# A change to a kernel

A Trainium2 kernel in raw Bass. Each change is traced through the code before it is run; then its result is given, and at the end why.

## The inputs

The reference program's inputs, by name, type and shape:

~~~text
x: float32 [64, 32, 256]
itok_B_1_198: int32 [64]
itok_B_0_7: int32 [64]
itok_B_0_6: int32 [64]
itok_B_0_15: int32 [64]
L0_cond_weights: float32 [200, 32, 32]
L0_attn_Wq: float32 [2048, 256]
L0_attn_Wk: float32 [2048, 256]
L0_attn_Wv: float32 [2048, 256]
L0_attn_Wg: float32 [2048, 256]
L0_attn_Wo: float32 [256, 2048]
L0_attn_Ws1: float32 [16, 256]
L0_attn_Ws2: float32 [1024, 16]
L0_attn_bs2: float32 [1024]
L0_attn_g_norm_weight: float32 [128]
L0_cond2_Wg: float32 [256, 1024]
L0_cond2_Wu: float32 [256, 1024]
L0_cond2_Wd: float32 [1024, 256]
L0_cond2_Ag: float32 [8, 256, 16]
L0_cond2_Bg: float32 [8, 16, 1024]
L0_cond2_Au: float32 [8, 256, 16]
L0_cond2_Bu: float32 [8, 16, 1024]
L0_cond2_Ad: float32 [8, 1024, 16]
L0_cond2_Bd: float32 [8, 16, 256]
L0_ffn_w1: float32 [682, 256]
L0_ffn_w3: float32 [682, 256]
L0_ffn_w2: float32 [256, 682]
L1_cond_W: float32 [256, 256]
L1_cond_A: float32 [8, 16, 256]
L1_cond_Bm: float32 [8, 256, 16]
L1_cond_scalings: float32 [8]
L1_attn_W_qkv: float32 [256, 768]
L1_attn_b_qkv: float32 [768]
L1_attn_W_dense: float32 [256, 256]
L1_attn_b_dense: float32 [256]
L1_cond2_W: float32 [16, 256, 256]
L1_cond2_b: float32 [16, 256]
L1_ffn_w_gate_up: float32 [1408, 256]
L1_ffn_w_down: float32 [256, 704]
~~~

## The kernel

This version passes the check below. Parts that the changes do not touch are left out, as marked.

~~~python
from contextlib import ExitStack
import concourse.bass as bass
from concourse import mybir
from concourse.bass import ds
F32 = mybir.dt.float32
F32R = mybir.dt.float32r
BF16 = mybir.dt.bfloat16
I32 = mybir.dt.int32
ALU = mybir.AluOpType
ACT = mybir.ActivationFunctionType
AX = mybir.AxisListType
P = 128
B, T, D = 64, 32, 256
BPG = P // T
G = B // BPG
KD = D // P
H0, DK, M0 = 16, 128, 64
HQ = 4
NQ = H0 // HQ
QW = HQ * DK
SW = HQ * M0
RS = 16
RQ = 32
RW = 3 * RQ
STEPS = NQ * G
SLICE = KD * 4 * QW // G
RING = 2
PARTS = 4
# ... lines 29 to 39 stand in the diff
        QUAD = 4
        TOK = QUAD * P
        LAST = STEPS - 1
        hs_hi = sb("hs_hi", [P, KD, G * P], F32R)
        hs_lo = sb("hs_lo", [P, KD, G * P], F32R)
        uT = sb("uT", [RW, G * P], F32R)
        w_raw = sb("w_raw", [P, RING, SLICE])
        w_hi = sb("w_hi", [P, 2, WIDE], F32R)
        w_lo = sb("w_lo", [P, 2, WIDE], F32R)
        w_o = sb("w_o", [P, 2, HQ, D])
# ... lines 50 to 52 left out
        w_s2 = sb("w_s2", [RW, H0 * M0], F32R)
        gn_col = sb("gn_col", [P, 1])
        cosb = sb("cosb", [P, TOK])
# ... lines 56 to 64 stand in the diff
        w_raw0 = [flat[:, 8 * TOK + j * PART:8 * TOK + (j + 1) * PART] for j in range(PARTS)]
        t1c, t1s, t2c, t2s = [sb(n, [P, TOK]) for n in ("t1c", "t1s", "t2c", "t2s")]
        v_s = sb("v_s", [P, 2, QW])
        gs = sb("gs", [P, 2, QW])
# ... lines 69 to 72 left out
        masked = sb("masked", [P, QW])
# ... lines 74 to 78 left out
        sme = sb("sme", [P, HQ])
        pT_s = sb("pT_s", [P, SW])
        sq = sb("sq", [P, QW])
        ms = sb("ms", [P, HQ])
        mse = sb("mse", [P, HQ])
        mhalf = sb("mhalf", [P, HQ])
        rstd = sb("rstd", [P, HQ])
        og = sb("og", [P, QW])
        ogT_s = sb("ogT_s", [P, QW])
        PJ = [psum(f"PJ{i}", [P, QW]) for i in range(2)]
        TA = psum("TA", [P, QW])
        TB = psum("TB", [P, QW])
        AW = psum("AW", [P, QW])
# ... lines 92 to 103 stand in the diff
        def pairs(ap):
# ... lines 105 to 109 left out
        def turn_of(j):
            q = j // QUAD
# ... lines 112 to 126 stand in the diff
        uT_ev = sem("uT_ev")
        consts = sem("consts")
        wo_scaled = sem("wo_scaled")
        w0_in = [sem(f"w0_in{j}") for j in range(PARTS)]
        w_next = [sem("w_next_even"), sem("w_next_odd")]
        w_first, w_second = sem("w_first"), sem("w_second")
        x1_mm, x2_mm, v_mm, g_mm = sem("x1_mm"), sem("x2_mm"), sem("v_mm"), sem("g_mm")
        x1_cos, x1_sin, x2_cos, x2_sin, qk_add = [sem(n) for n in "x1_cos x1_sin x2_cos x2_sin qk_add".split()]
        s_mm, cum_mm = sem("s_mm"), sem("cum_mm")
        esT_tr, pT_tr, ogT_tr = [sem(n) for n in ("esT_tr", "pT_tr", "ogT_tr")]
        esT_ev, pT_ev, ogT_ev = [sem(n) for n in ("esT_ev", "pT_ev", "ogT_ev")]
        v_ev = sem("v_ev")
        s_clip, s_exp, z_rec = sem("s_clip"), sem("s_exp"), sem("z_rec")
        a_mm, a_mask = sem("a_mm"), sem("a_mask")
        ok_mm, ok_z, ok_min, ok_exp = [sem(n) for n in ("ok_mm", "ok_z", "ok_min", "ok_exp")]
        p_sum, p_eps, p_z = sem("p_sum"), sem("p_eps"), sem("p_z")
        w2_mm, w2_mask = sem("w2_mm"), sem("w2_mask")
        o_mm, o_sq, o_ms, o_eps, o_rstd, o_gate, o_norm = [
            sem(n) for n in ("o_mm", "o_sq", "o_ms", "o_eps", "o_rstd", "o_gate", "o_norm")]
# ... lines 146 to 172 stand in the diff
            sp.dma_start(w_o[:, :, :, :].rearrange("p s h d -> p (s h) d"), wo[:, 0:2 * HQ, :]).then_inc(wo_in, 16)
            for n in range(LEAD, STEPS):
                m = (n - WO_AT) // G
                if n % G == WO_AT % G and 2 <= m < NQ:
                    sp.wait_ge(y_mm, (m - 1) * G)
                    sp.dma_start(w_o[:, m % 2, :, :], wo[:, m * HQ:(m + 1) * HQ, :]).then_inc(wo_in, 16)
                if n >= G + RING:
                    sp.wait_ge(w_second, n - G - RING + 2)
                sp.dma_start(w_raw[:, n % RING, :], w_slices[n, :, :]).then_inc(w_next[n % RING], 16)
# ... lines 182 to 188 stand in the diff
                slot, cols = n // G % 2, slice(n % G * SLICE, (n % G + 1) * SLICE)
                pool.wait_ge(w_first, n - G + PARTS + 1)
                pool.tensor_tensor(w_lo[:, slot, cols], w_raw[:, n % RING, :], w_hi[:, slot, cols].bitcast(F32),
                                   ALU.subtract).then_inc(w_second, 1)
            def rotate(j):
                q, _, kind, pair, _ = turn_of(j)
                to = turned[:, q % 2, kind, pair, :, :]
# ... lines 196 to 203 stand in the diff
                pool.wait_ge(o_rstd, i + 1)
# ... lines 205 to 211 stand in the diff
            m.then_inc(w_second, 1)
            for j in range(QUAD):
                rotate(j)
            split(G)
            pool.wait_ge(ld, 16 * LOADS)
# ... lines 217 to 222 left out
            for i in range(STEPS):
# ... lines 224 to 233 left out
                if i % G == 12 and 2 <= m < NQ:
                    pool.wait_ge(wo_in, 16 * m)
                    scale_out(m)
# ... lines 237 to 267 stand in the diff
                for n, (c, w, h) in list(enumerate(terms))[part]:
                    a = (kind * KD + c) * QW + (pair * 2 + half) * P
                    m = pe.matmul(banks_of(j)[half][:, :], w[:, slot, a:a + P], h[:, c, toks],
                                  start=(n == 0), stop=(n == len(terms) - 1))
                if part.stop is None:
                    m.then_inc(done, 1)
# ... lines 274 to 281 left out
            def x1(i):
# ... lines 283 to 289 stand in the diff
                if j < TURNS:
                    if part.start == 0:
                        pe.wait_ge(g_silu, i + 1)
                    quarter(j, 1, x2_mm, part)
            def proj_v(i, part):
                if part.start == 0:
                    pe.wait_ge(x1_sin, min(QUAD + i, TURNS))
                    pe.wait_ge(v_ev, i)
                    pe.wait_ge(w_second, i // G * G + 1)
                project(i, 2, PJ[0], v_mm, part)
            def proj_g(i, part):
                if part.start == 0:
                    pe.wait_ge(x2_sin, min(QUAD + i, TURNS))
                    pe.wait_ge(g_silu, i)
                project(i, 3, PJ[1], g_mm, part)
            def slots(i):
                pe.wait_ge(z_rec, i * 2)
                n = i // G
                pe.matmul(SC[:, 0:SW], uT[:, i % G * P:(i % G + 1) * P], w_s2[:, n * SW:(n + 1) * SW],
                          start=True, stop=True).then_inc(s_mm, 1)
            def running(i):
                pe.wait_ge(s_exp, i + 1)
                pe.matmul(SC[:, SW:2 * SW], m01[:, :], es[:, :], start=True, stop=True).then_inc(cum_mm, 1)
# ... lines 313 to 315 left out
                m.then_inc(done, 1)
# ... lines 317 to 322 stand in the diff
                pe.wait_ge(qk_add, QUAD * (q + 1))
                pe.wait_ge(w2_mask, i)
                for a in range(2):
                    for s in range(2):
                        for e in range(2):
                            rows = slice(e * M0, (e + 1) * M0)
                            m = pe.matmul([AW, TA][e][:, a * P:(a + 1) * P], turned[rows, q % 2, 1, a, s, toks],
                                          turned[rows, q % 2, 0, a, s, toks], start=(s == 0), stop=(s == 1))
# ... lines 331 to 337 stand in the diff
                m.then_inc(ok_mm, 1)
            def turn_og(i):
# ... lines 340 to 351 stand in the diff
                pe.wait_ge(p_z, i + 1)
                turn(TA, exz, SW // P, pT_tr)
# ... lines 354 to 359 stand in the diff
                m.then_inc(w2_mm, 1)
            def values(i):
# ... lines 362 to 380 stand in the diff
            slots(0)
            proj_v(0, A)
            proj_g(0, A)
            pe.wait_ge(ld, 16 * LOADS)
            running(0)
# ... lines 386 to 415 stand in the diff
                act.wait_ge(ready, n)
                act.activation(out_, in_, ACT.Copy).then_inc(done, 1)
            def v_out(i):
                copy(v_s[:, i % 2, :], PJ[0][:, :], v_mm, i + 1, v_ev)
# ... lines 420 to 422 left out
            def esT_out(i):
                act.wait_ge(w2_mm, i)
                copy(esT_s[:, :], TB[:, 0:SW], esT_tr, i + 1, esT_ev)
# ... lines 426 to 429 left out
            def split(n):
                slot, cols = n // G % 2, slice(n % G * SLICE, (n % G + 1) * SLICE)
                act.wait_ge(w_next[n % RING], 16 * ((n - G) // RING + 1))
                act.activation(w_hi[:, slot, cols], w_raw[:, n % RING, :], ACT.Copy).then_inc(w_first, 1)
            for j in range(PARTS):
# ... lines 435 to 472 stand in the diff
                for h in range(HQ):
                    cols = slice(h * M0, (h + 1) * M0)
# ... lines 475 to 503 stand in the diff
                dve.tensor_tensor(hs_lo[:, :, cols].rearrange("p c (g r) -> p g c r", g=2),
# ... lines 505 to 532 stand in the diff
                dve.tensor_scalar(sclip[:, :], SC[:, 0:SW], CLAMP, -CLAMP, ALU.min, ALU.max).then_inc(s_clip, 1)
            def z(i, half):
                dve.wait_ge(cum_mm, i + 1)
                dve.wait_ge(p_z, i)
                cols = slice(half * SW // 2, (half + 1) * SW // 2)
                dve.reciprocal(enz[:, cols], SC[:, SW:2 * SW][:, cols]).then_inc(z_rec, 1)
            def silu(i):
                dve.wait_ge(g_tanh, i + 1)
                dve.scalar_tensor_tensor(out=gs[:, i % 2, :], in0=gs[:, i % 2, :], scalar=1.0, in1=PJ[1][:, :],
# ... lines 542 to 573 stand in the diff
                dve.scalar_tensor_tensor(out=ok[:, :], in0=OE[:, 0:SW], scalar=-1.0, in1=enz[:, :],
# ... lines 575 to 608 stand in the diff
    FC = F // P
    W = 512
    RG = W // P
# ... lines 612 to 619 left out
        sb, psum, sem = k.tools(ctx)
        def split(name, shape):
            return sb(name + "_hi", shape, F32R), sb(name + "_lo", shape, F32R)
# ... lines 623 to 629 left out
        ones = sb("ones", [P, P])
        idx_i, idx_f = sb("idx2_i", [P, B], I32), sb("idx2_f", [P, B])
        hot = sb("hot2", [P, B])
# ... lines 633 to 642 left out
        bank = [psum(f"m{i}", [P, W]) for i in range(8)]
# ... lines 644 to 649 left out
        following_in, ad_mm, h_last, f_last, ug_mask = [
            sem("m0_" + n) for n in "following_in ad_mm h_last f_last ug_mask".split()]
        w_in = [sem(f"m0_w_in{n}") for n in range(6)]
        w_first, w_second, w_late = sem("m0_w_first"), sem("m0_w_second"), sem("m0_w_late")
# ... lines 654 to 705 left out
            def u_low(i):
                pool.wait_ge(u_first, i + 1)
                pool.tensor_tensor(ug_p[1][:, :], ugm[:, :], ug_p[0][:, :].bitcast(F32), ALU.subtract)
                pool.tensor_tensor(uu_p[1][:, :], uum[:, :], uu_p[0][:, :].bitcast(F32), ALU.subtract).then_inc(u_second, 1)
# ... lines 710 to 1009 left out
def weights1(sb, raw, idx, wc, aa, bm, scal, wqkv, bqkv, wden, bden, cneg, rcos, rsin):
    at, flat = [0], raw[:, :, :].rearrange("p s n -> p (s n)")
    def take(*shape, rows=P):
        width = shape[0] * shape[1] if len(shape) == 2 else shape[0]
        ap = flat[0:rows, at[0]:at[0] + width]
# ... lines 1015 to 1023 stand in the diff
    idx_i, wc_s, aa_s, bm_s, scal_s, wqkv_s, bqkv_s, wden_s, bden_s, cneg_s, rcos_s, rsin_s = here
# ... lines 1025 to 1031 stand in the diff
        r1, r2 = sb("r1", [P, 2 * NH, 4]), sb("r2", [P, 2 * NH, 4])
        v = sb("v3", [P, 2, D])
# ... lines 1034 to 1037 left out
        o, oT = sb("o3", [P, D]), sb("oT3", [P, KD, P])
        S = psum("S3", [P, 4, 512])
        A = psum("A3", [P, 512])
# ... lines 1041 to 1050 stand in the diff
            "w_in wq_abs wq_scale wq_rec wq_rnd wq_int").split()]
        PREP = G - last.R2 - last.R1
# ... lines 1053 to 1059 left out
        def _(sp):
            for to, of in last.loads[:2]:
                sp.dma_start(to, of).then_inc(w_in, 16)
            for to, of in last.loads[2:]:
                sp.dma_start(to, of).then_inc(following_in, 16)
            sp.wait_ge(following_in, 16 * (len(last.loads) - 2))
            for g in range(last.AHEAD):
                last.gather(sp, g, following_in)
# ... lines 1068 to 1074 stand in the diff
                rot = qk[:, :, 0:4]
                swapped = rot.rearrange("p h (s d) -> p h s d", s=2)[:, :, ::-1, :]
                cos = rcos_s[:, :].unsqueeze(1).to_broadcast([P, 2 * NH, 4])
                sin = rsin_s[:, :].rearrange("p (s d) -> p s d", s=2).unsqueeze(1).to_broadcast([P, 2 * NH, 2, 2])
                pool.tensor_tensor(r1[:, :, :], rot, cos, ALU.mult).then_inc(r_cos, 1)
                pool.tensor_tensor(r2[:, :, :].rearrange("p h (s d) -> p h s d", s=2), swapped, sin, ALU.mult).then_inc(r_sin, 1)
# ... lines 1081 to 1088 stand in the diff
            pool.tensor_scalar(last.hot[:, :], last.idx_f[:, :], last.slot[:, 0:1], None, ALU.is_equal).then_inc(e_hot, 1)
            pool.tensor_copy(last.be_s[:, :], last.be_raw[:, :]).then_inc(e_bias, 1)
            pool.wait_ge(e_hot, 1)
            pool.tensor_copy(last.hot_t[:, :, :], last.hot[:, :].unsqueeze(2).to_broadcast([last.BR, B, T])).then_inc(e_hot, 1)
            low = slice(last.LOW, last.BR)
            pool.wait_ge(e_hot, 2)
            pool.wait_ge(e_bias, 1)
# ... lines 1096 to 1102 stand in the diff
                for c in range(KD):
                    m = pe.transpose(A[:, c * P:(c + 1) * P], x_st[:, c * P:(c + 1) * P], k.ident[:, :])
                m.then_inc(xT_tr, 1)
# ... lines 1106 to 1149 left out
            def scores(g):
                for a in range(4):
                    for b in range(BPG):
                        for r in range(4):
                            m = score(a, r, b)
                m.then_inc(s_mm, 1)
            def values(g, e):
                for n in range(NH):
                    h = 4 * (n % 4) + n // 4
                    for b in range(BPG):
                        rows = slice(b * T, (b + 1) * T)
                        m = pe.matmul(O[rows, h * HD:(h + 1) * HD], eT[rows, n, :], v[rows, e, h * HD:(h + 1) * HD],
                                      start=True, stop=True, tile_position=(b * T, b * T))
                m.then_inc(o_mm, 1)
            def turn_o(g):
                pe.wait_ge(o_nrm, g + 1)
                for c in range(KD):
                    m = pe.transpose(O[:, c * P:(c + 1) * P], o[:, c * P:(c + 1) * P], k.ident[:, :])
                m.then_inc(oT_tr, 1)
# ... lines 1169 to 1176 stand in the diff
                    turn_o(g - 1)
# ... lines 1178 to 1257 left out
        def _(dve):
# ... lines 1259 to 1263 left out
            def heads(ap):
                return ap.rearrange("p (h d) -> p h d", d=HD)
# ... lines 1266 to 1272 left out
            def v_out(g):
                dve.wait_ge(v_mm, g + 1)
                dve.tensor_tensor(v[:, g % 2, :], A[:, 0:D], bqkv_s[:, 2 * D:3 * D], ALU.add).then_inc(v_add, 1)
# ... lines 1276 to 1293 left out
            def o_out(g):
                dve.wait_ge(o_mm, g + 1)
                dve.wait_ge(s_rec, g + 1)
                dve.tensor_tensor(heads(o[:, :]), heads(O[:, 0:D]), rs[:, :].unsqueeze(2).to_broadcast([P, NH, HD]),
# ... lines 1298 to 1303 stand in the diff
                (w, am, sc, rc), n = chunk(g)
                dve.wait_ge(w_in, 32)
                dve.tensor_reduce(am, w, AX.X, ALU.max, apply_absolute_value=True).then_inc(wq_abs, 1)
# ... lines 1307 to 1345 left out
RND = 12582912.0
# ... lines 1347 to 1352 left out
        self.idx_i, self.idx_f = sb("idx4_i", [self.BR, B], I32), sb("idx4_f", [self.BR, B])
        self.slot, self.hot = sb("slot4", [self.BR, 1]), sb("hot4", [self.BR, B])
# ... lines 1355 to 1374 left out
        sb, psum, sem = k.tools(ctx)
# ... lines 1376 to 1379 left out
        dg, ones, sw2 = sb("dg4", [P, R2, P]), sb("ones4", [P, P]), sb("sw2", [P, D])
# ... lines 1381 to 1424 left out
            def square(g):
                pool.wait_ge(y_sc, g + 1)
                s = row[:, g % 4, 1:2]
                pool.tensor_tensor(row[:, g % 4, 3:4], s, s, ALU.mult).then_inc(y_sq, 1)
# ... lines 1429 to 1652 left out
def build(nc, a, out):
    with ExitStack() as whole:
        made = []
        def tools(ctx):
            def sb(name, shape, dt=F32):
                return ctx.enter_context(nc.sbuf_tensor(name, shape, dt))
            def psum(name, shape, dt=F32):
                return ctx.enter_context(nc.psum_tensor(name, shape, dt))
            def sem(name):
                made.append(nc.alloc_semaphore(name=name))
                return made[-1]
# ... lines 1664 to 1670 left out
        sb, _, sem = tools(whole)
        k.ident = sb("ident", [P, P])
        k.pcol = sb("pcol", [P, 1])
        k.prow = sb("prow", [P, 1])
        xres = sb("xres", [P, G, D])
# ... lines 1676 to 1687 left out
        mlp0(nc, k, xres, raw, loads1, *[a[n] for n in MLP0])
        last = Last(sb, *[a[n] for n in MLP1])
# ... lines 1690 to 1696 stand in the diff
def layout(i):
    import numpy as np
    def rows(a, n=P):
# ... lines 1700 to 1733 left out
def constants():
# ... lines 1735 to 1743 left out
    turn0 = np.tile((np.arange(T, dtype=np.float32)[:, None] * inv0[None].astype(np.float32)).T, (2, QW // T))
# ... lines 1745 to 1751 stand in the diff
        "mask_scale": seen * np.float32(DK ** -0.5), "mask01": seen,
        "cneg": np.tile(later, (BPG, 1)), "rcos1": cos1, "rsin1": sin1,
# ... lines 1754 to 1768 left out
~~~

## The check

Each version is built for the chip and then run in the instruction-level simulator with its race detector on. The run must end, and the outputs must be finite and agree with the reference within bounds. A version can fail by a data race, a semaphore race, a deadlock, NaN or inf, wrong values, a read of memory that it has not written, or a refusal by the build. The simulator fills memory that was never written with NaN and refuses most reads of bytes that still belong to an earlier tile.

## Change 1, to the kernel above

~~~diff
--- before.py
+++ after.py
@@ -29,11 +29,10 @@
 LEAD = G + 1
 CLAMP = 32.0
 RMS_EPS = 1e-5
-def attention0(nc, k, xres, x, cond, wcond, w_slices, wo, ws1, ws2b, gnorm, rope_cos, rope_sin, maskA, mask01):
+def attention0(nc, k, xres, x, cond, wcond, w_slices, wo, ws1, ws2b, ucol, gnorm, rope_cos, rope_sin, maskA, mask01):
     with ExitStack() as ctx:
         sb, psum, sem = k.tools(ctx)
         ident = k.ident
-        NW = -(-wcond.shape[0] // P)
         TW = T * T
         WIDE = KD * 4 * QW
         PART = WIDE // PARTS
@@ -56,9 +55,8 @@
         sinb = sb("sinb", [P, TOK])
         mA = sb("mA", [P, P])
         m01 = sb("m01", [P, P])
-        idx_i = sb("idx_i", [P, B], I32)
-        idx_f = sb("idx_f", [P, NW, B])
-        hot = sb("hot", [P, NW, B])
+        idx_i = sb("idx_i", [B, 1], I32)
+        u_col = sb("u_col", [RW, 1])
         turned = sb("turned", [P, 2, 2, 2, 2, TOK])
         flat = turned[:, :, :, :, :, :].rearrange("p b n a s t -> p (b n a s t)")
         bd = flat[:, 0:G * P].rearrange("p (g r) -> p g r", g=G)
@@ -92,12 +90,9 @@
         SC = psum("SC", [P, QW])
         OE = psum("OE", [P, QW])
         OO = psum("OO", [P, QW])
-        assert NW == 2 and TW == 2 * QW
-        last = wcond.shape[0] - P
-        gs_flat = gs[:, :, :].rearrange("p s n -> p (s n)")
-        table = [[gs_flat[:, 0:QW], gs_flat[:, QW:TW]], [t1c[0:last, :], t1s[0:last, :]]]
+        chosen = v_s[0:B, :, :].rearrange("p s n -> p (s n)")
         s2_raw = [t2c[0:RW, :], t2s[0:RW, :]]
-        chosen = [masked[0:B, :], og[0:B, :]]
+        products = [(t1c, t1s, t2c, t2s), (masked, og, sq, ogT_s)]
         scratch = nc.dram_tensor("chosen_rows", (B, TW), F32, kind="Internal").ap()
         def heads(ap, n=HQ):
             return ap.rearrange("p (h d) -> p h d", h=n)
@@ -112,15 +107,16 @@
             kind, pair = j % QUAD // 2, j % 2
             return q, q // QUAD % 2, kind, pair, slice(q % QUAD * TOK, (q % QUAD + 1) * TOK)
         def banks_of(j):
-            return (PJ[0], PJ[1]) if j >= QUAD or j % 2 == 0 else (OE, OO)
+            return (PJ[0], PJ[1]) if j >= QUAD or j % 2 == 0 else (TA, TB)
+        def products_of(j):
+            return products[0 if j >= QUAD else j % 2]
         WO_AT = 4 + RING
         TURNS = QUAD * (STEPS // QUAD)
         ld = sem("ld")
         x_in = sem("x_in")
-        table_in, idx_in, idx_cast, idx_cut, hot_set = [sem(n) for n in "table_in idx_in idx_cast idx_cut hot_set".split()]
-        row_mm, row_ev, row_out, bd_in, wo_in = [sem(n) for n in "row_mm row_ev row_out bd_in wo_in".split()]
-        bd_zero = sem("bd_zero")
-        u_ones, u_high, s2_in, s2_first, s2_second = [sem(n) for n in "u_ones u_high s2_in s2_first s2_second".split()]
+        idx_in, row_in, row_out, bd_zero, bd_in, wo_in = [sem(n) for n in "idx_in row_in row_out bd_zero bd_in wo_in".split()]
+        u_high, s2_in, s2_first, s2_second = [sem(n) for n in "u_high s2_in s2_first s2_second".split()]
+        w0_second, x_more = sem("w0_second"), sem("x_more")
         s1_in, s1_first, s1_second = [sem(n) for n in "s1_in s1_first s1_second".split()]
         hsT_mm, hs_first, hs_second = sem("hsT_mm"), sem("hs_first"), sem("hs_second")
         uT_mm = sem("uT_mm")
@@ -146,27 +142,24 @@
         g_tanh, g_silu = sem("g_tanh"), sem("g_silu")
         y_mm, y_add = sem("y_mm"), sem("y_add")
         block = ctx.enter_context(nc.Block())
-        LOADS = 5
+        LOADS = 6
         @block.sync
         def _(sp):
-            sp.dma_start(idx_i[:, :], cond.partition_broadcast(P)).then_inc(idx_in, 16)
-            rows = wcond.rearrange("w a c -> w (a c)")
-            for c in range(NW):
-                for h in range(2):
-                    n = int(table[c][h].shape[0])
-                    sp.dma_start(table[c][h], rows[c * P:c * P + n, h * QW:(h + 1) * QW]).then_inc(table_in, 16)
+            sp.dma_start(idx_i[:, :], cond.unsqueeze(1)).then_inc(idx_in, 16)
+            xg = x.rearrange("(g p) d -> p g d", p=P)
             sp.dma_start(w_s1[:, :, :], ws1).then_inc(s1_in, 16)
-            sp.dma_start(xres[:, :, :], x.rearrange("(g p) d -> p g d", p=P)).then_inc(x_in, 16)
-            sp.wait_ge(row_ev, 2)
             for h in range(2):
-                sp.dma_start(scratch[:, h * QW:(h + 1) * QW], chosen[h]).then_inc(row_out, 16)
-            sp.wait_ge(row_out, 32)
+                sp.dma_start(s2_raw[h], ws2b[:, h * QW:(h + 1) * QW]).then_inc(s2_in, 16)
+            sp.dma_start(xres[:, 0:G // 2, :], xg[:, 0:G // 2, :]).then_inc(x_in, 16)
+            sp.dma_start(xres[:, G // 2:G, :], xg[:, G // 2:G, :]).then_inc(x_more, 16)
+            sp.wait_ge(row_in, 16)
+            sp.dma_start(scratch, chosen).then_inc(row_out, 16)
+            sp.wait_ge(row_out, 16)
             sp.wait_ge(bd_zero, 1)
             for b in range(BPG):
                 blk = slice(b * T, (b + 1) * T)
                 sp.dma_start(bd[blk, :, blk], scratch.rearrange("(g b) (a c) -> b a g c", b=BPG, a=T)[b]).then_inc(bd_in, 16)
-            for h in range(2):
-                sp.dma_start(s2_raw[h], ws2b[:, h * QW:(h + 1) * QW]).then_inc(s2_in, 16)
+            sp.dma_start(u_col[:, :], ucol).then_inc(ld, 16)
             for to, of in ((cosb, rope_cos), (sinb, rope_sin), (mA, maskA), (m01, mask01), (gn_col, gnorm)):
                 sp.dma_start(to[:, :], of).then_inc(ld, 16)
             sp.dma_start(w_raw[:, G % RING, :], w_slices[G, :, :]).then_inc(w_next[G % RING], 16)
@@ -182,7 +175,9 @@
         @block.gpsimd
         def _(pool):
             pool.memset(bd, 0.0).then_inc(bd_zero, 1)
-            pool.memset(uT[:, :].bitcast(F32), 1.0).then_inc(u_ones, 1)
+            pool.wait_ge(idx_in, 16)
+            pool.indirect_dma_start(chosen, None, wcond.rearrange("w a c -> w (a c)"),
+                                    bass.IndirectOffsetOnAxis(ap=idx_i[:, 0:1], axis=0)).then_inc(row_in, 16)
             pool.memset(mhalf[:, :], -0.5).then_inc(consts, 1)
             pool.wait_ge(consts, 1)
             def split(n):
@@ -196,8 +191,9 @@
                 if q >= 2:
                     pool.wait_ge(a_mm, QUAD * (q - 1))
                 pool.wait_ge(x2_sin, j + 1)
-                pool.tensor_tensor(to[:, 0, :], t1c[:, :], t2s[:, :], ALU.subtract)
-                pool.tensor_tensor(to[:, 1, :], t2c[:, :], t1s[:, :], ALU.add).then_inc(qk_add, 1)
+                x1c, x1s, x2c, x2s = products_of(j)
+                pool.tensor_tensor(to[:, 0, :], x1c[:, :], x2s[:, :], ALU.subtract)
+                pool.tensor_tensor(to[:, 1, :], x2c[:, :], x1s[:, :], ALU.add).then_inc(qk_add, 1)
             def norm(i):
                 pool.wait_ge(o_eps, i + 1)
                 pool.tensor_tensor(rstd[:, :], mse[:, :], mhalf[:, :], ALU.pow).then_inc(o_rstd, 1)
@@ -205,7 +201,7 @@
                 pool.wait_ge(o_gate, i + 1)
                 pool.tensor_tensor(heads(og[:, :]), heads(og[:, :]),
                                    rstd[:, :].unsqueeze(2).to_broadcast([P, HQ, DK]), ALU.mult).then_inc(o_norm, 1)
-            for j in range(PARTS):
+            for j in range(PARTS // 2, PARTS):
                 cols = slice(j * PART, (j + 1) * PART)
                 pool.wait_ge(w_first, j + 1)
                 m = pool.tensor_tensor(w_lo[:, 0, cols], w_raw0[j], w_hi[:, 0, cols].bitcast(F32), ALU.subtract)
@@ -237,31 +233,26 @@
             norm(LAST)
         @block.tensor
         def _(pe):
-            pe.wait_ge(table_in, 16 * 2 * NW)
-            pe.wait_ge(hot_set, 1)
-            for h in range(2):
-                for c in range(NW):
-                    n = int(table[c][h].shape[0])
-                    m = pe.matmul([OE, OO][h][0:B, :], hot[0:n, c, :], table[c][h], start=(c == 0), stop=(c == NW - 1))
-                m.then_inc(row_mm, 1)
             banks = (PJ[0], PJ[1], TA, TB, AW, SC, OE, OO)
             pe.wait_ge(x_in, 16)
-            pe.wait_ge(row_ev, 2)
             pe.wait_ge(bd_in, 16 * BPG)
             for g in range(G):
+                if g == G // 2:
+                    pe.wait_ge(x_more, 16)
                 for c in range(KD):
                     m = pe.matmul(banks[g // 2][:, (g % 2 * KD + c) * P:(g % 2 * KD + c + 1) * P],
                                   xres[:, g, c * P:(c + 1) * P], bd[:, g, :], start=True, stop=True)
                 if g % 2:
                     m.then_inc(hsT_mm, 1)
-            pe.wait_ge(s1_second, 1)
-            for n in range(4):
-                pe.wait_ge(hs_second, max(2 * n + 2, (3, 4, 5, 6)[n]))
+            def low_rank():
+                pe.wait_ge(s1_second, 1)
                 terms = [(c, w, h) for c in range(KD) for w, h in ((s1_hi, hs_hi), (s1_hi, hs_lo), (s1_lo, hs_hi))]
-                for j, (c, w, h) in enumerate(terms):
-                    m = pe.matmul([TA, TB, AW, SC][n][0:RW, :], w[:, c, :], h[:, c, n * 512:(n + 1) * 512],
-                                  start=(j == 0), stop=(j == len(terms) - 1))
-                m.then_inc(uT_mm, 1)
+                for n, bank in enumerate((AW, SC, OE, OO)):
+                    pe.wait_ge(hs_second, n + 5)
+                    for j, (c, w, h) in enumerate(terms):
+                        m = pe.matmul(bank[0:RW, :], w[:, c, :], h[:, c, n * 512:(n + 1) * 512],
+                                      start=(j == 0), stop=(j == len(terms) - 1))
+                    m.then_inc(uT_mm, 1)
             def quarter(j, half, done, part=slice(0, None)):
                 _, slot, kind, pair, toks = turn_of(j)
                 terms = [(c, w, h) for c in range(KD) for w, h in ((w_hi, hs_hi), (w_hi, hs_lo), (w_lo, hs_hi))]
@@ -283,7 +274,8 @@
                 j = QUAD + i
                 if j < TURNS:
                     pe.wait_ge(v_ev, i + 1)
-                    pe.wait_ge(w_second, max(1, j // G * G + 1 - G // 2))
+                    if j >= G:
+                        pe.wait_ge(w_second, j // G * G + 1 - G // 2)
                     quarter(j, 0, x1_mm)
             def x2(i, part):
                 j = QUAD + i
@@ -317,6 +309,7 @@
             def turn_es(i):
                 pe.wait_ge(s_exp, i + 1)
                 pe.wait_ge(ogT_ev, i - 1) if i >= 2 else None
+                pe.wait_ge(qk_add, QUAD) if i == 0 else None
                 turn(TB, es, SW // P, esT_tr)
             def scores(i):
                 q, toks = i // QUAD, slice(i % QUAD * P, (i % QUAD + 1) * P)
@@ -331,7 +324,7 @@
                 m.then_inc(a_mm, 1)
             def slot_scores(i):
                 pe.wait_ge(a_mask, i + 1)
-                pe.wait_ge(y_add, i - 1) if i >= 2 else None
+                pe.wait_ge(ok_z, i)
                 for h in range(HQ):
                     m = pe.matmul(OE[:, h * M0:(h + 1) * M0], masked[:, h * P:(h + 1) * P], es[:, h * M0:(h + 1) * M0],
                                   start=True, stop=True)
@@ -340,12 +333,12 @@
                 pe.wait_ge(esT_ev, min(i + 2, STEPS))
                 pe.wait_ge(o_norm, i + 1)
                 turn(TB, og, HQ, ogT_tr)
-            def heads_out(i, oks):
+            def heads_out(i):
                 pe.wait_ge(ogT_ev, i + 1)
-                pe.wait_ge(ok_z, oks)
+                pe.wait_ge(a_mask, min(i + 3, STEPS))
                 pe.wait_ge(wo_scaled, i // G + 1)
                 for h in range(HQ):
-                    m = pe.matmul(OE[:, 0:D], ogT_s[:, h * P:(h + 1) * P], w_o[:, i // G % 2, h, :],
+                    m = pe.matmul(AW[:, 2 * P:2 * P + D], ogT_s[:, h * P:(h + 1) * P], w_o[:, i // G % 2, h, :],
                                   start=(h == 0), stop=(h == HQ - 1))
                 m.then_inc(y_mm, 1)
             def turn_p(i):
@@ -354,6 +347,7 @@
             def slot_weights(i):
                 pe.wait_ge(pT_ev, i + 1)
                 pe.wait_ge(esT_ev, i + 1)
+                pe.wait_ge(y_add, i - 1) if i >= 2 else None
                 for h in range(HQ):
                     rows, col = slice(h % 2 * M0, (h % 2 + 1) * M0), slice(h // 2 * P, (h // 2 + 1) * P)
                     m = pe.matmul([AW, TA][h % 2][:, col], esT_s[rows, col], pT_s[rows, col], start=True, stop=True)
@@ -362,19 +356,22 @@
                 pe.wait_ge(w2_mask, i + 1)
                 pe.wait_ge(v_ev, i + 1)
                 pe.wait_ge(o_gate, i)
+                pe.wait_ge(o_sq, i)
                 for h in range(HQ):
                     m = pe.matmul(OO[:, h * P:(h + 1) * P], masked[:, h * P:(h + 1) * P], v_s[:, i % 2, h * P:(h + 1) * P],
                                   start=True, stop=True)
                 m.then_inc(o_mm, 1)
-            A, Z = slice(0, None), None
-            pe.wait_ge(w_second, 1)
-            pe.wait_ge(hs_second, G // 2)
-            for j in range(QUAD):
-                if j >= 2:
-                    pe.wait_ge(x1_sin, j - 1)
+            A = slice(0, None)
+            pe.wait_ge(w0_second, PARTS // 2)
+            pe.wait_ge(hs_second, 4)
+            for j in range(2):
                 quarter(j, 0, x1_mm)
-                if j >= 2:
-                    pe.wait_ge(x2_sin, j - 1)
+                quarter(j, 1, x2_mm)
+            low_rank()
+            for j in range(2, QUAD):
+                pe.wait_ge(x1_sin, j - 1)
+                quarter(j, 0, x1_mm)
+                pe.wait_ge(x2_sin, j - 1)
                 quarter(j, 1, x2_mm)
             pe.wait_ge(uT_ev, 4)
             pe.wait_ge(s2_second, 2)
@@ -386,30 +383,31 @@
             turn_es(0)
             for i in range(STEPS):
                 more = i < LAST
+                if i >= 1:
+                    values(i - 1)
+                scores(i)
                 x1(i)
-                scores(i)
-                x2(i, slice(0, 4))
+                if more:
+                    slots(i + 1)
                 slot_scores(i)
-                x2(i, slice(4, None))
+                if i >= 2:
+                    heads_out(i - 2)
+                x2(i, A)
+                turn_p(i)
+                if more:
+                    running(i + 1)
                 if i >= 1:
                     turn_og(i - 1)
                 if more:
-                    proj_v(i + 1, slice(0, 3))
-                    slots(i + 1)
-                    proj_v(i + 1, slice(3, None))
-                if i >= 1:
-                    heads_out(i - 1, i + 1)
-                turn_p(i)
-                if more:
-                    running(i + 1)
-                    proj_g(i + 1, slice(0, 3))
+                    proj_v(i + 1, A)
                 slot_weights(i)
                 if more:
-                    proj_g(i + 1, slice(3, None))
                     turn_es(i + 1)
-                values(i)
+                    proj_g(i + 1, A)
+            values(LAST)
+            heads_out(LAST - 1)
             turn_og(LAST)
-            heads_out(LAST, STEPS)
+            heads_out(LAST)
         @block.scalar
         def _(act):
             def copy(out_, in_, ready, n, done):
@@ -435,38 +433,44 @@
                 part = slice(j * G // PARTS, (j + 1) * G // PARTS)
                 act.dma_start(w_raw0[j].rearrange("p (g n) -> p g n", n=SLICE),
                               w_slices[part, :, :].rearrange("g p n -> p g n")).then_inc(w0_in[j], 16)
-            for h in range(2):
-                act.wait_ge(row_mm, h + 1)
-                act.activation(chosen[h], [OE, OO][h][0:B, :], ACT.Copy).then_inc(row_ev, 1)
             act.wait_ge(s1_in, 16)
             act.activation(s1_hi[:, :, :], w_s1[:, :, :], ACT.Copy).then_inc(s1_first, 1)
-            for j in range(PARTS):
+            act.wait_ge(s2_in, 32)
+            for h in range(2):
+                act.activation(w_s2[:, h * QW:(h + 1) * QW], s2_raw[h], ACT.Copy).then_inc(s2_first, 1)
+            def w_high(j):
                 act.wait_ge(w0_in[j], 16)
-                act.activation(w_hi[:, 0, j * PART:(j + 1) * PART], w_raw0[j],
-                               ACT.Copy).then_inc(w_first, 1)
+                act.activation(w_hi[:, 0, j * PART:(j + 1) * PART], w_raw0[j], ACT.Copy).then_inc(w_first, 1)
+            w_high(0)
+            w_high(1)
             for n, bank in enumerate((PJ[0], PJ[1], TA, TB, AW, SC, OE, OO)):
                 act.wait_ge(hsT_mm, n + 1)
                 act.activation(hs_hi[:, :, 2 * n * P:(2 * n + 2) * P].rearrange("p c (g r) -> p g c r", g=2),
                                bank[:, :].rearrange("p (g c r) -> p g c r", g=2, c=KD), ACT.Copy).then_inc(hs_first, 1)
-            act.wait_ge(s2_in, 32)
-            for h in range(2):
-                act.activation(w_s2[:, h * QW:(h + 1) * QW], s2_raw[h], ACT.Copy).then_inc(s2_first, 1)
-            act.wait_ge(u_ones, 1)
-            for n in range(4):
+            w_high(2)
+            w_high(3)
+            act.wait_ge(ld, 16 * LOADS)
+            for n, bank in enumerate((AW, SC, OE, OO)):
                 act.wait_ge(uT_mm, n + 1)
-                for r in (RQ, 0, 2 * RQ):
-                    m = act.activation(uT[r:r + RS, n * 512:(n + 1) * 512], [TA, TB, AW, SC][n][r:r + RS, :], ACT.Copy)
-                m.then_inc(u_high, 1)
+                act.activation(uT[:, n * 512:(n + 1) * 512], bank[0:RW, :], ACT.Identity, bias=u_col[:, 0:1]).then_inc(u_high, 1)
             s_e(0)
             v_out(0)
             g_t(0)
             esT_out(0)
             split(G)
+            def square(i):
+                act.wait_ge(o_mm, i + 1)
+                act.wait_ge(o_ms, i)
+                act.activation(sq[:, :], OO[:, :], ACT.Square).then_inc(o_sq, 1)
+            def ogT_out(i):
+                act.wait_ge(y_mm, i)
+                copy(ogT_s[:, :], TB[:, :], ogT_tr, i + 1, ogT_ev)
             for i in range(STEPS):
                 more = i < LAST
                 if i >= 1:
-                    act.wait_ge(y_mm, i - 1)
-                    copy(ogT_s[:, :], TB[:, :], ogT_tr, i, ogT_ev)
+                    square(i - 1)
+                if LEAD + i < STEPS:
+                    split(LEAD + i)
                 act.wait_ge(ok_min, i + 1)
                 act.wait_ge(p_z, i)
                 act.wait_ge(p_sum, i)
@@ -475,29 +479,29 @@
                     act.activation(ex[:, cols], ok[:, cols], ACT.Exp, scale=-1.0, bias=mn[:, h:h + 1]).then_inc(ok_exp, 1)
                 if more:
                     s_e(i + 1)
-                    v_out(i + 1)
                 act.wait_ge(w2_mm, i)
                 copy(pT_s[:, :], TA[:, 0:SW], pT_tr, i + 1, pT_ev)
-                if LEAD + i < STEPS:
-                    split(LEAD + i)
+                if i >= 1:
+                    ogT_out(i - 1)
                 if more:
+                    v_out(i + 1)
+                    esT_out(i + 1)
                     g_t(i + 1)
-                    esT_out(i + 1)
-                act.wait_ge(o_mm, i + 1)
-                act.wait_ge(o_ms, i)
-                act.activation(sq[:, :], OO[:, :], ACT.Square).then_inc(o_sq, 1)
-            act.wait_ge(y_mm, LAST)
-            copy(ogT_s[:, :], TB[:, :], ogT_tr, STEPS, ogT_ev)
+            square(LAST)
+            ogT_out(LAST)
         @block.vector
         def _(dve):
-            dve.wait_ge(idx_in, 16)
-            dve.tensor_copy(idx_f[:, 0, :], idx_i[:, :]).then_inc(idx_cast, 1)
-            dve.wait_ge(idx_cast, 1)
-            dve.tensor_scalar(idx_f[:, 1, :], idx_f[:, 0, :], float(-P), None, ALU.add).then_inc(idx_cut, 1)
-            dve.wait_ge(idx_cut, 1)
-            dve.tensor_scalar(hot[:, :, :], idx_f[:, :, :], k.prow[:, 0:1], None, ALU.is_equal).then_inc(hot_set, 1)
             dve.wait_ge(s1_first, 1)
             dve.tensor_tensor(s1_lo[:, :, :], w_s1[:, :, :], s1_hi[:, :, :].bitcast(F32), ALU.subtract).then_inc(s1_second, 1)
+            low = slice(2 * RQ, RW)
+            dve.wait_ge(s2_first, 2)
+            for h in range(2):
+                cols = slice(h * QW, (h + 1) * QW)
+                dve.tensor_tensor(w_s2[low, cols], s2_raw[h][low, :], w_s2[low, cols].bitcast(F32), ALU.subtract).then_inc(s2_second, 1)
+            for j in range(PARTS // 2):
+                cols = slice(j * PART, (j + 1) * PART)
+                dve.wait_ge(w_first, j + 1)
+                dve.tensor_tensor(w_lo[:, 0, cols], w_raw0[j], w_hi[:, 0, cols].bitcast(F32), ALU.subtract).then_inc(w0_second, 1)
             for n, bank in enumerate((PJ[0], PJ[1], TA, TB, AW, SC, OE, OO)):
                 dve.wait_ge(hs_first, n + 1)
                 cols = slice(2 * n * P, (2 * n + 2) * P)
@@ -505,28 +509,18 @@
                                   bank[:, :].rearrange("p (g c r) -> p g c r", g=2, c=KD),
                                   hs_hi[:, :, cols].bitcast(F32).rearrange("p c (g r) -> p g c r", g=2),
                                   ALU.subtract).then_inc(hs_second, 1)
-            low = slice(2 * RQ, RW)
-            dve.wait_ge(s2_first, 2)
-            for h in range(2):
-                cols = slice(h * QW, (h + 1) * QW)
-                dve.tensor_tensor(w_s2[low, cols], s2_raw[h][low, :], w_s2[low, cols].bitcast(F32), ALU.subtract).then_inc(s2_second, 1)
-            for n in range(4):
-                dve.wait_ge(u_high, n + 1)
-                rows, cols = slice(RQ, RQ + RS), slice(n * 512, (n + 1) * 512)
-                dve.tensor_tensor(uT[rows, cols], [TA, TB, AW, SC][n][rows, :], uT[rows, cols].bitcast(F32),
-                                  ALU.subtract).then_inc(uT_ev, 1)
             dve.wait_ge(ld, 16 * LOADS)
             dve.wait_ge(s2_second, 2)
             def x1_by_cos(j):
                 dve.wait_ge(x1_mm, j + 1)
-                dve.wait_ge(qk_add, j)
-                dve.tensor_tensor(t1c[:, :], banks_of(j)[0][:, :], cosb[:, :], ALU.mult).then_inc(x1_cos, 1)
+                dve.wait_ge(qk_add, j if j >= QUAD else max(j - 1, 0))
+                dve.tensor_tensor(products_of(j)[0][:, :], banks_of(j)[0][:, :], cosb[:, :], ALU.mult).then_inc(x1_cos, 1)
             def x1_by_sin(j):
-                dve.tensor_tensor(t1s[:, :], banks_of(j)[0][:, :], sinb[:, :], ALU.mult).then_inc(x1_sin, 1)
+                dve.tensor_tensor(products_of(j)[1][:, :], banks_of(j)[0][:, :], sinb[:, :], ALU.mult).then_inc(x1_sin, 1)
             def x2_by_both(j):
                 dve.wait_ge(x2_mm, j + 1)
-                dve.tensor_tensor(t2c[:, :], banks_of(j)[1][:, :], cosb[:, :], ALU.mult).then_inc(x2_cos, 1)
-                dve.tensor_tensor(t2s[:, :], banks_of(j)[1][:, :], sinb[:, :], ALU.mult).then_inc(x2_sin, 1)
+                dve.tensor_tensor(products_of(j)[2][:, :], banks_of(j)[1][:, :], cosb[:, :], ALU.mult).then_inc(x2_cos, 1)
+                dve.tensor_tensor(products_of(j)[3][:, :], banks_of(j)[1][:, :], sinb[:, :], ALU.mult).then_inc(x2_sin, 1)
             def clip(i):
                 dve.wait_ge(s_mm, i + 1)
                 dve.wait_ge(s_exp, i)
@@ -542,32 +536,47 @@
                                          op0=ALU.add, op1=ALU.mult).then_inc(g_silu, 1)
             def y_out(i):
                 dve.wait_ge(y_mm, i + 1)
-                dve.tensor_tensor(xres[:, i % G, :], OE[:, 0:D], xres[:, i % G, :], ALU.add).then_inc(y_add, 1)
+                dve.tensor_tensor(xres[:, i % G, :], AW[:, 2 * P:2 * P + D], xres[:, i % G, :], ALU.add).then_inc(y_add, 1)
             def gated(i):
                 dve.wait_ge(g_silu, i + 1)
+                dve.wait_ge(o_mm, i + 1)
                 dve.wait_ge(ogT_tr, i)
                 dve.tensor_tensor(og[:, :], OO[:, :], gs[:, i % 2, :], ALU.mult).then_inc(o_gate, 1)
+            def u_low(n):
+                dve.wait_ge(u_high, n + 1)
+                rows, cols = slice(RQ, RQ + RS), slice(n * 512, (n + 1) * 512)
+                dve.tensor_tensor(uT[rows, cols], (AW, SC, OE, OO)[n][rows, :], uT[rows, cols].bitcast(F32),
+                                  ALU.subtract).then_inc(uT_ev, 1)
+            def norm_sum(i):
+                dve.wait_ge(o_sq, i + 1)
+                dve.tensor_reduce(ms[:, :], heads(sq[:, :]), AX.X, ALU.add).then_inc(o_ms, 1)
+                dve.wait_ge(o_ms, i + 1)
+                dve.wait_ge(p_eps, i + 1)
+                dve.wait_ge(o_rstd, i)
+                dve.scalar_tensor_tensor(out=mse[:, :], in0=ms[:, :], scalar=1.0 / DK, in1=sme[:, :],
+                                         op0=ALU.mult, op1=ALU.add).then_inc(o_eps, 1)
             for j in range(QUAD):
                 x1_by_cos(j)
                 x1_by_sin(j)
                 x2_by_both(j)
+                if j == 1:
+                    for n in range(4):
+                        u_low(n)
             clip(0)
             z(0, 0)
             z(0, 1)
-            silu(0)
             for i in range(STEPS):
                 j, more = QUAD + i, i < LAST
-                if j < TURNS:
-                    x1_by_cos(j)
+                silu(i)
+                if i >= 1:
+                    gated(i - 1)
                 dve.wait_ge(a_mm, i + 1)
                 dve.wait_ge(o_mm, i)
                 for odd, bank in enumerate((AW, TA)):
                     m = dve.tensor_tensor(pairs(masked[:, :])[:, :, odd, :], evens(bank), twice(mA), ALU.mult)
                 m.then_inc(a_mask, 1)
                 if i >= 1:
-                    gated(i - 1)
-                if j < TURNS:
-                    x1_by_sin(j)
+                    norm_sum(i - 1)
                 dve.wait_ge(ok_mm, i + 1)
                 dve.wait_ge(z_rec, 2 * i + 2)
                 dve.wait_ge(ok_exp, HQ * i)
@@ -575,34 +584,30 @@
                                          op0=ALU.mult, op1=ALU.mult).then_inc(ok_z, 1)
                 dve.wait_ge(ok_z, i + 1)
                 dve.tensor_reduce(mn[:, :], heads(ok[:, :]), AX.X, ALU.min).then_inc(ok_min, 1)
-                if j < TURNS:
-                    x2_by_both(j)
                 if more:
                     clip(i + 1)
+                if j < TURNS:
+                    x1_by_cos(j)
+                    x1_by_sin(j)
+                if i >= 2:
+                    y_out(i - 2)
                 dve.wait_ge(ok_exp, HQ * (i + 1))
                 dve.tensor_reduce(sm[:, :], heads(ex[:, :]), AX.X, ALU.add).then_inc(p_sum, 1)
                 dve.wait_ge(p_sum, i + 1)
                 dve.scalar_tensor_tensor(out=sme[:, :], in0=sm[:, :], scalar=RMS_EPS, in1=sm[:, :],
                                          op0=ALU.mult, op1=ALU.mult).then_inc(p_eps, 1)
-                if i >= 1:
-                    y_out(i - 1)
+                if j < TURNS:
+                    x2_by_both(j)
                 if more:
                     z(i + 1, 0)
+                    z(i + 1, 1)
                 dve.wait_ge(w2_mm, i + 1)
                 for odd, bank in enumerate((AW, TA)):
                     m = dve.tensor_tensor(pairs(masked[:, :])[:, :, odd, :], evens(bank), twice(m01), ALU.mult)
                 m.then_inc(w2_mask, 1)
-                if more:
-                    z(i + 1, 1)
-                    silu(i + 1)
-                dve.wait_ge(o_sq, i + 1)
-                dve.tensor_reduce(ms[:, :], heads(sq[:, :]), AX.X, ALU.add).then_inc(o_ms, 1)
-                dve.wait_ge(o_ms, i + 1)
-                dve.wait_ge(p_eps, i + 1)
-                dve.wait_ge(o_rstd, i)
-                dve.scalar_tensor_tensor(out=mse[:, :], in0=ms[:, :], scalar=1.0 / DK, in1=sme[:, :],
-                                         op0=ALU.mult, op1=ALU.add).then_inc(o_eps, 1)
+            y_out(LAST - 1)
             gated(LAST)
+            norm_sum(LAST)
             y_out(LAST)
 def mlp0(nc, k, xres, raw, following, idx, wg, wu, wd, ag, au, ad, bg, bu, bd, w1, w3, w2):
     F = wg.shape[2]
@@ -1015,9 +1020,9 @@
         at[0] += width
         return ap.rearrange("p (a b) -> p a b", b=shape[1]) if len(shape) == 2 else ap
     idx_i = sb("idx3_i", [P, B], I32)[:, :]
-    to = [idx_i, take(KD, D), take(KD, P), take(D), take(1), take(KD, 3 * D), take(3 * D), take(KD, D), take(D, rows=1),
+    to = [idx_i, take(KD, D), take(KD, P), take(D), take(1), take(KD, 3 * D), take(3 * D), take(KD, D), take(D),
           take(T), take(4), take(4)]
-    of = [idx.partition_broadcast(P), wc, aa, bm, scal, wqkv, bqkv.partition_broadcast(P), wden, bden.unsqueeze(0),
+    of = [idx.partition_broadcast(P), wc, aa, bm, scal, wqkv, bqkv.partition_broadcast(P), wden, bden.partition_broadcast(P),
           cneg, rcos, rsin]
     return to, list(zip(to, of))
 def attention1(nc, k, xres, here, last):
@@ -1025,7 +1030,6 @@
     HD, NH = 16, 16
     with ExitStack() as ctx:
         sb, psum, sem = k.tools(ctx)
-        ones = sb("ones3", [1, P])
         idx_f, hot = sb("idx3_f", [P, B]), sb("hot3", [P, B])
         x_st, xT, am_, cT = sb("x_st3", [P, D]), sb("xT3", [P, KD, P]), sb("am3", [P, P]), sb("cT3", [P, KD, P])
         qk = sb("qk3", [P, 2 * NH, 32])
@@ -1041,10 +1045,10 @@
         QK = psum("QK3", [P, 512])
         KT = psum("KT3", [P, 512])
         O = psum("O3", [P, 512])
-        (following_in, ones_set, idx_cast, hot_set, x_copy, xT_tr, xT_ev, a_mm, a_mask, c_mm, cT_ev, qk_mm, v_mm, qk_add,
+        (following_in, b_add, idx_cast, hot_set, x_copy, xT_tr, xT_ev, a_mm, a_mask, c_mm, cT_ev, qk_mm, v_mm, qk_add,
          v_add, r_cos, r_sin, r_sum, qT_tr, kT_tr, qT_ev, kT_ev, s_mm, s_cut, s_max, s_sub, s_exp, s_sum, s_rec, e_tr,
          o_mm, o_nrm, oT_tr, oT_ev, y_mm, y_add, pads) = [sem("a1_" + n) for n in (
-            "following_in ones_set idx_cast hot_set x_copy xT_tr xT_ev a_mm a_mask c_mm cT_ev qk_mm v_mm qk_add "
+            "following_in b_add idx_cast hot_set x_copy xT_tr xT_ev a_mm a_mask c_mm cT_ev qk_mm v_mm qk_add "
             "v_add r_cos r_sin r_sum qT_tr kT_tr qT_ev kT_ev s_mm s_cut s_max s_sub s_exp s_sum s_rec e_tr "
             "o_mm o_nrm oT_tr oT_ev y_mm y_add pads").split()]
         w_in, wq_abs, wq_scale, wq_rec, wq_rnd, wq_int = [sem("a1_" + n) for n in (
@@ -1068,7 +1072,6 @@
             sp.wait_ge(following_in, 16 * (len(last.loads) - 2 + last.AHEAD * BPG))
         @block.gpsimd
         def _(pool):
-            pool.memset(ones[:, :], 1.0).then_inc(ones_set, 1)
             pool.memset(qk[:, :, :], 0.0).then_inc(pads, 1)
             def front(g):
                 pool.wait_ge(qk_add, g + 1)
@@ -1081,8 +1084,13 @@
                 pool.wait_ge(r_cos, g + 1)
                 pool.wait_ge(r_sin, g + 1)
                 pool.tensor_tensor(rot, r1[:, :, :], r2[:, :, :], ALU.add).then_inc(r_sum, 1)
+            def bias(g):
+                pool.wait_ge(x_copy, g + 1)
+                xr = xres[:, ds(g, 1), :].rearrange("p a d -> p (a d)")
+                pool.tensor_tensor(xr, xr, bden_s[:, :], ALU.add).then_inc(b_add, 1)
             with pool.Fori(0, G) as g:
                 front(g)
+                bias(g)
             pool.wait_ge(following_in, 16 * (len(last.loads) - 2))
             pool.tensor_copy(last.idx_f[:, :], last.idx_i[:, :]).then_inc(idx4_cast, 1)
             pool.wait_ge(idx4_cast, 1)
@@ -1096,7 +1104,6 @@
             pool.tensor_tensor(last.be_s[low, :], last.be_raw[low, :], last.be_s[low, :].bitcast(F32), ALU.subtract).then_inc(e_bias, 1)
         @block.tensor
         def _(pe):
-            pe.wait_ge(ones_set, 1)
             def turn_x(g):
                 pe.wait_ge(x_copy, g + 1)
                 pe.wait_ge(v_add, g)
@@ -1169,8 +1176,8 @@
             def dense(g):
                 pe.wait_ge(oT_ev, g + 1)
                 for c in range(KD):
-                    pe.matmul(O[:, 0:D], oT[:, c, :], wden_s[:, c, :], start=(c == 0), stop=False)
-                pe.matmul(O[:, 0:D], ones[0:1, :], bden_s[0:1, :], start=False, stop=True).then_inc(y_mm, 1)
+                    m = pe.matmul(O[:, 0:D], oT[:, c, :], wden_s[:, c, :], start=(c == 0), stop=(c == KD - 1))
+                m.then_inc(y_mm, 1)
             def step(g, e, prev=True, far=True):
                 condition(g + 1)
                 if prev:
@@ -1298,6 +1305,7 @@
                                   ALU.mult).then_inc(o_nrm, 1)
             def y_out(g):
                 dve.wait_ge(y_mm, g + 1)
+                dve.wait_ge(b_add, g + 1)
                 xr = xres[:, ds(g, 1), :].rearrange("p a d -> p (a d)")
                 dve.tensor_tensor(xr, O[:, 0:D], xr, ALU.add).then_inc(y_add, 1)
             def rounding(g):
@@ -1690,7 +1698,7 @@
         attention1(nc, k, xres, here1, last)
         renew()
         mlp1(nc, k, xres, out, last)
-ATT0 = "x cond wcond w_slices wo ws1 ws2b gnorm rope_cos rope_sin mask_scale mask01".split()
+ATT0 = "x cond wcond w_slices wo ws1 ws2b ucol gnorm rope_cos rope_sin mask_scale mask01".split()
 MLP0 = "ada0 wg wu wd ag au ad bg bu bd w1 w3 w2".split()
 ATT1 = "ada1 wc aa bm scal wqkv1 bqkv1 wden bden cneg rcos1 rsin1".split()
 MLP1 = "expert we be slot w1i w2i".split()
@@ -1745,7 +1753,7 @@
     cos1, sin1 = rotary(4)
     later = np.where(np.arange(T)[None] > np.arange(T)[:, None], np.float32(-1e30), np.float32(0))
     return {
-        "identity": np.eye(P, dtype=np.float32),
+        "identity": np.eye(P, dtype=np.float32), "ucol": (np.arange(RW) % (2 * RQ) == RS).astype(np.float32).reshape(RW, 1),
         "slot": np.where(np.arange(3 * 16) // 16 == 1, -1, np.arange(3 * 16) % 16).astype(np.float32).reshape(3 * 16, 1),
         "pcol": (np.arange(P) // 16).astype(np.float32).reshape(P, 1), "prow": np.arange(P, dtype=np.float32).reshape(P, 1),
         "rope_cos": np.cos(turn0), "rope_sin": np.sin(turn0),
~~~

### Trace

1. Hunks in order.
- Setup: `ucol` is a new argument. `idx_i` becomes [B,1] and `u_col` [96,1]. `chosen` is rows 0:64 of `v_s`. `products` adds `masked, og, sq, ogT_s`. Odd first turns move to TA/TB.
- Semaphores: `row_in`, `w0_second` and `x_more` are added. `LOADS` is 6.
- Sync: one index load, x in two halves, one scratch store.
- Pool: an indirect gather; `w_lo` parts 2,3 only; `products_of`.
- PE: the table matmuls go, `low_rank` moves to AW/SC/OE/OO, `heads_out` moves to AW[256:512], and the loop is reordered.
- ACT: `w_high`, `uT` through Identity plus bias, reordered loop.
- DVE: hot code goes, `w_lo` parts 0,1 arrive, `u_low`, `norm_sum`, reordered loop.
- attention1: dense bias moves from a matmul to Pool `bias(g)`, with `b_add`.
- Host: `ucol`.

2. Gather. Are indices and destination ready? Pool waits `idx_in` 16, then gathers 64 rows of 1024 fp32. `chosen` is 2*512 = 1024 wide. SP waits `row_in` 16, stores, waits `row_out` 16 and `bd_zero`, then fills `bd`. The first later writer of `v_s` is `v_out(0)`, behind `v_mm`, itself behind `bd_in`. GpSimd is an allowed issuer for indirect DMA.

3. First weights. `turned` holds 8192 columns: `bd` is 0:2048 and `w_raw0` is 4096:8192. Kinds 0 and 1 use weight columns 0:2048, which are parts 0,1; `pe.wait_ge(w0_second, PARTS // 2)` covers both. Kinds 2 and 3 come with `proj_v` and the `proj_g` after it; `proj_v` waits `w_second` 1. For j=16 the wait is 9, that is 1 plus splits 16..23 = 2048 columns. This closes.

4. x halves: PE waits `x_more` at g=8, before reading groups 8..15.

5. `low_rank` bank reuse: n=0..3 waits `hs_second` 5,6,7,8. AW, SC, OE, OO are drained at exactly those counts, and the data needs 2,4,6,8. Both needs are met. `quarter` 0 and 1 use PJ and TA/TB after count 4, which drains all four.

6. `uT`. The old ones sat in pad rows; now `ucol` is 1 at rows 16 and 80. This equals the old result if pad columns of `ws1` are zero and only those two rows of `ws2b` carry bias. The layout lines are left out. All 96 rows are written by `bank[0:RW, :]`. `u_low` subtracts at rows 32:48, where the bias is 0. `ld` reaches 96: `u_col` plus five loads.

7. Product buffers. j=2 waits `qk_add` 1 (rotate 0 finished with `t1c`), j=3 waits 2, j=4 waits 4. TA/TB for j=3 wait `x1_sin` 2 and `x2_sin` 2. `masked` is next written after `a_mm` 1, and `scores(0)` waits `qk_add` 4. `turn_es(0)` waits `qk_add` 4 before TB. `s2_raw` in `t2c/t2s` is read before DVE's own first product there. No overlap remains.

8. AW is shared by scores, slot weights and the output. Can PE write `AW[:, 256:512]` while DVE reads the lower half? `heads_out(i-2)` waits `a_mask` i+1, so the score read is over. `slot_weights(i)` waits `y_add` i-1, so `y_out(i-2)` is over. For i=3: `heads_out(1)` follows `slot_weights(2)`, which waited `y_add` 1. At the end `heads_out(63)` needs `ogT_ev` 64, hence `o_norm` 64, hence `gated(63)`, which follows `y_out(62)` on DVE's FIFO. Each accumulation group finishes before another start clears the bank's bits.

9. TB. `turn_es(i+1)` waits `ogT_ev` i; `turn_og(i-1)` waits `esT_ev` i+1. `turn_es(1)` follows `slot_weights(0)`, which waited `esT_ev` 1. `turn_og(63)` follows `heads_out(62)`, which waited `ogT_ev` 63. Clean.

10. `es` and `masked`. `slots(i+1)` now precedes `slot_scores(i)`; can `s_e(i+1)` overwrite `es` early? ACT first passes `ok_min` i+1, which follows `ok_mm` i+1, so the PE read is done. `a_mask(i)` waits `o_mm` i and `w2_mask(i)` waits `w2_mm` i+1, so `masked` is free each time. `gs` for i+1 is rewritten after `g_mm` i+2, behind `turn_og(i-1)` and so behind `gated(i-1)`.

11. `sme`: `norm_sum(i-1)` reads it before DVE issues `p_eps(i)`, and waits `p_eps` i. `sq` waits `o_ms`, and `mse` waits `o_rstd`.

12. OO has two readers. `square(i-1)` on ACT and `gated(i-1)` on DVE both open at `o_mm` i. Formerly `gated` came after a DVE wait on `o_sq`, which serialized them. Now nothing orders ACT's read against DVE's. There is no byte conflict, as both only read; `values` waits both `o_gate` and `o_sq` before overwriting. The Trainium skill's PSUM page says two engines on one bank and quadrant collide on hardware, reads against reads included. Whether this simulator's detector reports two reads is not shown. This remains open.

13. Deadlock at i=1. PE: `values(0)` needs `w2_mask` 1, from DVE trip 0. DVE: `silu(1)` needs `g_t(1)`, ACT trip 0, `gated(0)` needs `o_mm` 1, then `a_mask`. ACT `square(0)` frees `norm_sum(0)`. `turn_p(1)` needs `p_z` 2, `turn_og(0)` needs `o_norm` 1, then come `proj_v(2)` and `slot_weights(1)`. At i=20, `heads_out(18)` needs `ogT_ev` 19, made in ACT trip 19, whose wait `y_mm` 18 is met by PE trip 19. SP at n=38 needs `y_mm` 16, given in PE trip 17, while ACT needs that slice at trip 21. Split n=32 at i=15 overwrites slot 0 kind 0, last read for j=15 at i=11. Tail: `y_out(62)`, `gated(63)`, `norm_sum(63)`, `y_out(63)` match PE's order. Pool's loop body is partly left out; no cycle shows in the printed lines.

14. attention1. `bden_s` is broadcast to 128 rows; `take` advances by width, so offsets stay. Pool adds after `x_copy` g+1, DVE adds after `b_add` g+1, and each group gets the bias once. Dense stops at c=KD-1. The load precedes the block, as for `rcos_s`, though those waits are left out.

15. Forecast. Every write-involving pair traced has an order, and operands are legal. The riskiest new access is the AW output region, closed by `pe.wait_ge(a_mask, min(i + 3, STEPS))` and `pe.wait_ge(y_add, i - 1)`. The doubt ranked first is the unordered ACT and DVE read of OO, then the unseen pad layout. A pass is more likely than not.

Verdict before the run: it passes the check (chance of passing: 66 in 100).

### Result

The version failed with a data race.

~~~text
PsumBankConflict: PSUM bank conflict (core 0): DVE READ(OO) and the earlier Activation READ(OO) both use PSUM bank 7, partitions 0-31, and nothing orders them: the earlier instruction is Activation instruction #39 and engine DVE is only synchronized with Activation instructions through #38.
Prior Instruction I-6761 : ACT Activation wait:S[o_ms]>=0 out=[dt.float32@sq_set:[[512, 128], [1, 512]]] in=[dt.float32@OO_set:[[512, 128], [1, 512]], 0, 1, 0] func=ActivationFunctionType.Square  update:S[o_sq]++1
Current Instruction I-8599 : DVE TensorTensor wait:S[ogT_tr]>=0 out=[dt.float32@og_set:[[512, 128], [1, 512]]] in=[dt.float32@OO_set:[[512, 128], [1, 512]], dt.float32@gs_set:[[1024, 128], [1, 512]]] op=AluOpType.mult  update:S[o_gate]++1
~~~

## Trying a fix

Step 12 found it. Activation #39 is `square(0)`, the DVE TensorTensor `gated(0)`: both read OO, bank 7, and DVE knows Activation only through #38. The repair must make `gated(i)` wait `o_sq` i+1, as the reordering lost that. The other printed banks have their orders.

~~~diff
--- before.py
+++ after.py
@@ -541,4 +541,5 @@
                 dve.wait_ge(g_silu, i + 1)
                 dve.wait_ge(o_mm, i + 1)
+                dve.wait_ge(o_sq, i + 1)
                 dve.wait_ge(ogT_tr, i)
                 dve.tensor_tensor(og[:, :], OO[:, :], gs[:, i % 2, :], ALU.mult).then_inc(o_gate, 1)
~~~

With the wait, DVE reads OO only after ACT's Square has completed. No cycle follows: `square(i)` needs `o_mm` i+1, which `gated(i)` needs too, and `o_ms` i, given by `norm_sum(i - 1)` earlier on DVE. `silu(i + 1)` already waits for the `g_t(i + 1)` before that Square in ACT's order. The remaining risk is a fault this one hid: left-out Pool lines, the unseen pad layout, or the new `bias(g)`. A pass is likely. Chance of passing: 83 in 100.

The patched version passed the check.

The pass confirms that the added `o_sq` wait removes the reported conflict and that no other fault then shows on the check's inputs; the patched version was not run on a chip. It cures the fault: the two reads of `OO` can no longer overlap, and the rest of the change stays. The try's "must" is too strict: `square(i)` waiting for `o_gate` i+1 would also order the two reads, though that was not run. The kept `o_mm` wait in `gated` is now implied by `o_sq`. No run tested `bias(g)` or another hunk alone.

## Why change 1 failed

The deciding rule, in the message, is that two different engines may not touch one bank and quadrant with nothing ordering them, two reads included; the Trainium skill's PSUM page says that they collide when they do so at once.

In the passing kernel, trip i of DVE waited `o_sq` i + 1 before its `ms` reduce, and `gated(i)` came later on the same queue. The change moved `gated` ahead of that reduce, now in `norm_sum`. On a chip an overlap would raise `PSUM_COLLISION` and mostly return wrong data; not run here.

The trace in hindsight. Step 12 found the exact pair, then left it "open" because "Whether this simulator's detector reports two reads is not shown". The step itself cited the rule for reads against reads, so the unordered pair should have counted as a likely failure. Its remark "There is no byte conflict" was beside the point, since the rule goes by bank and quadrant.

Step 15 then rested its forecast of a pass on "Every write-involving pair" and wrongly called the AW output region the "riskiest new access", although it ranked the doubt about `OO` first. Step 11 looked at `sq` and its `o_ms` wait without setting `OO` against it.

Step 13 has a slip without effect on the result: `turn_of` gives j=15 kind 1, so kind 0 of slot 0 is last read for j=13, at i=9. The other doubt, the pad layout of step 6, is unchanged in the patched version, so its pass speaks against that doubt for the simulator's inputs.

To carry over. When a reorder moves a PSUM access ahead of a wait on another engine's semaphore, list every access to the same bank and 32-partition quadrant and require an order between any two from different engines, even where both only read.
